# A change to a kernel

A Trainium2 kernel in raw Bass. Each change is traced through the code before it is run; then its result is given, and at the end why.

## The inputs

From the reference program:

~~~python
kernel_name = 'mk_xattn_ffn_d1_seqx_r4_f3a2e8'
~~~

The reference program's inputs, by name, type and shape:

~~~text
x: float32 [8, 256, 256]
ctx_1024: float32 [8, 256, 256]
mask_Bx1x1xS2_fk0: float32 [8, 1, 1, 256]
L0_xattn_Wq: float32 [256, 256]
L0_xattn_bq: float32 [256]
L0_xattn_Wk: float32 [256, 256]
L0_xattn_bk: float32 [256]
L0_xattn_Wv: float32 [256, 256]
L0_xattn_bv: float32 [256]
L0_xattn_Wo: float32 [256, 256]
L0_xattn_bo: float32 [256]
L0_ffn_w_gate: float32 [256, 8]
L0_ffn_c_fc: float32 [8, 256, 768]
L0_ffn_c_proj: float32 [8, 384, 256]
~~~

## The kernel

This version passes the check below. Parts that the changes do not touch are left out, as marked.

~~~python
from contextlib import ExitStack
import numpy as np
import concourse.bass as bass
from concourse import mybir
F32 = mybir.dt.float32
BF16 = mybir.dt.bfloat16
U32 = mybir.dt.uint32
I32 = mybir.dt.int32
ALU = mybir.AluOpType
ACT = mybir.ActivationFunctionType
AX = mybir.AxisListType
P = 128
B, S, D, H = 8, 256, 256, 16
# ... lines 14 to 18 left out
KC = D // P
FC = FF // P
UNITS = 16
NPROB = 6
QUAD = 4
EPS = 1e-5
MASK_BIG = -1e9
RW = D + 2
PAD_TOK = B * S
REGION = CAP + P
XROWS = E * REGION + 3 * P
SLOT_LOST = 1 << 17
MAXPAIR = (B * S * TOPK // P + E - 1 + 1) // 2
MAXBLK = 2 * MAXPAIR + 2
LATE = 4
AHEAD = 12
KNOWN = B - 2
PEELED = AHEAD
RESTBLK = MAXBLK - AHEAD
MATCH_K = (0, 1, 0)
MATCH_Q = (1, 0, 0)
ROWS3 = 3 * DH
KQ_LOADS = 9
R_MASK = 6 * DH
R_MAX = R_MASK + 3
R_END = R_MAX + 3
AT = {
    "CT": 0, "K": 1, "XT": 5, "Q": 7, "second K": 9, "second Q": 10,
    "lead": 7, "lead of 2": 0,
    "NM0": 11, "NM1": 2, "PF": 3, "V": 4, "WO": 6, "X2": 12, "LG": 13, "BO": 12,
    "values": 5,
# ... lines 50 to 56 stand in the diff
             ("LG", B - 1), ("PF", B - 1), ("CNT", B)]
MISC_PLAN = (("PF", -2), ("NM1", 0), ("WO", -1), ("V", 1), ("NM0", 1), ("X2", -1), ("LG", -1))
# ... lines 59 to 67 stand in the diff
def maxima_at(it, u):
    if it + 1 >= B:
        return ()
    if it > 0:
        return (u,)
    first = sum(FIRST_MAXIMA.get(w, 0) for w in range(u))
    return range(first, first + FIRST_MAXIMA.get(u, 0))
def projected(it):
    return (it + 2,) if it < B - 2 else ()
def start_unit(n):
    return UNITS * (n - 2) - (AT["lead of 2"] if n == 2 else AT["lead"])
def projected_at(it, unit, after):
    return [n for n in range(2, B) if start_unit(n) + after == UNITS * it + unit]
def second_at(it, unit, kind):
    return projected_at(it, unit, AT[kind])
def misc_at(it, unit):
# ... lines 84 to 89 stand in the diff
        pieces.append(("UNREAD", UNREAD[it, unit]))
    return pieces + [(kind, it + rel) for kind, rel in MISC_PLAN if unit == place(kind, it) and 0 <= it + rel]
MISC_ORDER = FIRST_MISC + [piece for it in ITERATIONS for u in range(UNITS) for piece in misc_at(it, u)] + TAIL_MISC
MISC_NO = {piece: k for k, piece in enumerate(MISC_ORDER)}
def by_chunk(ap):
    return ap.rearrange("p (c t) -> p c t", c=KC)
def later(t, least):
    return not isinstance(t, int) or t >= least
def program(nc, x, ctx_in, mask, Wq, bq, Wk, bk, Wv, bv, Wo, bo, w_gate, c_fc, c_proj, out):
    x_t = x.rearrange("b (t p) d -> b p t d", p=P)
    c_t = ctx_in.rearrange("b (t p) d -> b p t d", p=P)
    out_rows = out.rearrange("b s d -> (b s) d")
    out_t = out.rearrange("b (t p) d -> b p t d", p=P)
    slots = nc.dram_tensor("slots", (XROWS, RW), F32, kind="Internal").ap()
    mparts_d = nc.dram_tensor("mparts_d", (B, 3, S), BF16, kind="Internal").ap()
    kparts_d = [nc.dram_tensor(f"kparts_d{i}", (KC, P, 3, S), BF16, kind="Internal").ap() for i in range(2)]
    qparts_d = [nc.dram_tensor(f"qparts_d{i}", (KC, P, 3, S), BF16, kind="Internal").ap() for i in range(2)]
    with ExitStack() as es:
        def sb(name, shape, dt=F32):
            return es.enter_context(nc.sbuf_tensor(name, shape, dt))
        def sem(name):
            return es.enter_context(nc.semaphore(name))
        bank = [es.enter_context(nc.psum_tensor(f"bank{i}", [P, 512], F32)) for i in range(8)]
        MXB, STB, AVB, MISC = bank[0:2], bank[2:4], bank[4:6], bank[6:8]
        DIRECT = (bank[0], bank[1], bank[4], bank[5])
        X = sb("X", [P, NT, D])
        CX = sb("CX", [P, (3 * TB + 2 * TB) * D])
        C = CX[:, 0:3 * TB * D].rearrange("p (s d) -> p s d", d=D)
        XN = CX[:, 3 * TB * D:].rearrange("p (q t d) -> p q t d", q=2, t=TB)
        wq = sb("wq", [P, KC, D]); wk = sb("wk", [P, KC, D]); wv = sb("wv", [P, KC, D])
# ... lines 120 to 135 left out
        before = sb("before", [P, P]); ones = sb("ones", [P, P])
# ... lines 137 to 147 left out
        KF = sb("KF", [P, 2, KC * S]); QF = sb("QF", [P, 2, KC * S])
# ... lines 149 to 192 left out
        wk_in = sem("wk_in"); wv_in = sem("wv_in"); bob_in = sem("bob_in"); ones_in = sem("ones_in"); wq_in = sem("wq_in"); wrest_in = sem("wrest_in"); mask_in = sem("mask_in")
# ... lines 194 to 201 left out
        stats1 = sem("stats1"); bq4_ready = sem("bq4_ready")
# ... lines 203 to 234 left out
        EVACUATED = {"CT": ct_ready, "XT": xt_ready, "K": kf_ready, "Q": qf_ready, "V": v_ready,
                     "NM0": nmt_ready[0], "NM1": nmt_ready[1], "WO": xmid_ready, "X2": x2t_ready,
# ... lines 237 to 244 left out
        def normalize1(eng, n):
            q = n % 2
            eng.wait_ge(rs1_ready, n + 1)
            if n >= 1:
                eng.wait_ge(xn_ready, TB * n)
            if n >= 2:
                wait_misc(eng, "XT", n - 2)
            for t in range(TB):
                eng.tensor_scalar(XN[:, q, t, :], X[:, TB * n + t, :], mv1[:, n, t, 0:1], rs1[:, n, t:t + 1],
                                  ALU.subtract, ALU.mult).then_inc(xn_ready, 1)
# ... lines 255 to 263 left out
        def rest_of_keys(eng, n):
            first_rest(eng, n, KF, KP, KREST, kp0_ready, krest_ready, kp_ready)
        def rest_of_queries(eng, n):
            first_rest(eng, n, QF, QP, QREST, qp0_ready, qrest_ready, qp_ready)
        def last_of_keys(eng, n):
            last_part(eng, n, KP, KREST, kp1_ready, kp_ready)
        def last_of_queries(eng, n):
            last_part(eng, n, QP, QREST, qp1_ready, qp_ready)
        def split_keys(eng, n):
            rest_of_keys(eng, n)
            last_of_keys(eng, n)
        def split_queries(eng, n):
            rest_of_queries(eng, n)
            last_of_queries(eng, n)
        def split(eng, n):
            rest_of_keys(eng, n)
            rest_of_queries(eng, n)
            last_of_keys(eng, n)
            last_of_queries(eng, n)
        block = es.enter_context(nc.Block())
        @block.sync
        def _(sp):
            def load_context(n):
                if n >= 3:
                    wait_misc(sp, "CT", n - 3)
                r = n % 3
                sp.dma_start(C[:, TB * r:TB * (r + 1), :], c_t[n]).then_inc(c_in[n], 16)
            def load_rows(n):
                sp.dma_start(X[:, TB * n:TB * (n + 1), :], x_t[n]).then_inc(x_in[n], 16)
# ... lines 293 to 300 stand in the diff
            for i in range(3):
                sp.dma_start(KS[R_MAX:R_END, i], QS[R_MASK:R_MAX, 0]).then_inc(ones_in, 16)
                if i > 0:
                    sp.dma_start(QS[R_MASK:R_MAX, i], QS[R_MASK:R_MAX, 0]).then_inc(ones_in, 16)
            sp.wait_ge(mask_split, 1)
            sp.dma_start(mparts_d, mparts[:]).then_inc(mask_out, 16)
            load_rows(2)
            sp.dma_start(bob[:], bo.partition_broadcast(P)).then_inc(bob_in, 16)
            def load_output_weights(j):
                for i in range(2):
                    sp.dma_start(wo[32 * j + DH * i:32 * j + DH * (i + 1), :, :],
                                 Wo.rearrange("(i g j d) n -> j i d g n", i=2, g=2, d=DH)[j, i]).then_inc(wrest_in, 16)
                    sp.dma_start(bvc[32 * j + DH * i:32 * j + DH * (i + 1), :],
                                 bv.rearrange("(i g j d) -> j i d g", i=2, g=2, d=DH)[j, i],
                                 allow_slow_non_contiguous=True).then_inc(wrest_in, 16)
            def load_router():
                sp.dma_start(wg[:], w_gate.rearrange("(k p) e -> p k e", p=P), allow_slow_non_contiguous=True).then_inc(wrest_in, 16)
            def load_up(e):
                sp.dma_start(wf[:, e * KC * 2 * FF:(e + 1) * KC * 2 * FF].rearrange("p (k f) -> p k f", k=KC),
                             c_fc[e].rearrange("(k p) f -> p k f", p=P)).then_inc(we_in, 16)
            def write_parts(n, parts, ready, back, dram):
                sp.wait_ge(ready, n + 1)
                sp.dma_start(dram[n % 2].rearrange("c p j t -> p c (j t)"),
                             parts[:].rearrange("p c j t -> p c (j t)")).then_inc(back[n % 2], 16)
            def read_rows(n, dst, own, other, match, back, dram):
                sp.wait_ge(back[n % 2], 16 * (n // 2 + 1))
                sp.dma_start(dst[own:own + ROWS3],
                             dram[n % 2].rearrange("c (h d) j t -> (d j) (c h) t", d=DH)).then_inc(kq_in[n % 3], 16)
# ... lines 329 to 336 left out
            def max_rows(n, half):
                sp.wait_ge(nmt_ready[half], n + 1)
                if n >= 3:
                    sp.wait_ge(st_ready, UNITS * (n - 2))
                for j in range(3):
                    sp.dma_start(query_rows(n)[R_MAX + j:R_MAX + j + 1, 8 * half:8 * half + 8, :],
                                 NMT[8 * j:8 * j + 8, half, :]).then_inc(nm_in[half], 16)
            def load_weights(it):
                if it < E - LATE:
                    load_up(it)
                for e in range(E - LATE, E):
                    if late_after[e] == it - 1:
                        sp.wait_ge(st_ready, UNITS * it)
                        load_up(e)
                for e in {4: (4, 5), 5: (6, 7)}.get(it, (it,) if it < 4 else ()):
                    sp.dma_start(wp[:, e * FC * D:(e + 1) * FC * D].rearrange("p (k d) -> p k d", k=FC),
                                 c_proj[e].rearrange("(k p) d -> p k d", p=P)).then_inc(we_in, 16)
            def store_rows(n):
                sp.wait_ge(xmid_ready, n + 1)
                sp.dma_start(out_t[n], X[:, TB * n:TB * (n + 1), :]).then_inc(out_stored[n >= KNOWN], 16)
            def mask_rows(n):
                sp.dma_start(KS[R_MASK:R_MAX, n % 3, :, :],
                             mparts_d[n].unsqueeze(1).broadcast_to([3, H, S])).then_inc(kq_in[n % 3], 16)
            def write_keys(n):
                write_parts(n, KP, kp_ready, kd_out, kparts_d)
            def write_queries(n):
                write_parts(n, QP, qp_ready, qd_out, qparts_d)
            def read_keys(n):
                read_rows(n, KS[:, n % 3], ROWS3, 0, MATCH_K, kd_out, kparts_d)
            def read_queries(n):
                read_rows(n, query_rows(n), 0, ROWS3, MATCH_Q, qd_out, qparts_d)
            load_output_weights(0)
            sp.wait_ge(mask_out, 16)
            mask_rows(0)
            mask_rows(1)
            write_keys(0)
            load_output_weights(1)
# ... lines 374 to 391 stand in the diff
                    mask_rows(n)
                    sp.wait_ge(kq_in[(n - 2) % 3], KQ_LOADS * 16 * ((n - 2) // 3 + 1))
                    write_keys(n)
                    write_queries(n)
                    read_keys(n)
                    read_queries(n)
                    if n == B - 1:
# ... lines 399 to 408 stand in the diff
            def pad_expert(e):
                row = sp.value_load(pad_at[0:1, e:e + 1], min_val=0, max_val=XROWS - P)
                sp.dma_start(slots[bass.ds(row, P), :], pad_row[:]).then_inc(slots_padded, 16)
            def load_block(t, u):
                row = sp.value_load(table[0:1, 0, bass.ds(t, 1)], min_val=0, max_val=XROWS - P)
                if later(t, 2):
                    sp.wait_ge(tx_ready, t - 1)
                sp.dma_start(XG[:, u, :], slots[bass.ds(row, P), 0:D]).then_inc(xg_in[u], 16)
            def load_gates(t, u):
                row = sp.value_load(table[0:1, 0, bass.ds(t, 1)], min_val=0, max_val=XROWS - P)
                if later(t, 2):
                    sp.wait_ge(added[u], (t - u) * 8)
                sp.dma_start(GG[:, u, :], slots[bass.ds(row, P), D:RW]).then_inc(gg_in[u], 16)
            max_rows(B - 1, 1)
            load_weights(B - 1)
            sp.wait_ge(ahead_ready, 1)
            for i in range(2):
                sp.wait_ge(scattered[i], 16 * TB * TOPK * (KNOWN // 2))
            load_block(0, 0)
            load_block(1, 1)
            load_gates(0, 0)
            load_gates(1, 1)
            store_rows(B - 2)
            load_block(2, 0)
            load_block(3, 1)
            store_rows(B - 1)
            load_block(4, 0)
            load_gates(2, 0)
# ... lines 437 to 463 left out
        def _(pool):
# ... lines 465 to 469 left out
            def layernorm1(n):
                pool.wait_ge(stats1, TB * (n + 1))
# ... lines 472 to 501 left out
                scatter_begin(n)
                for t in range(TB):
                    scatter_rows(n, t)
            def rows_of_values(count):
                pool.wait_ge(av_done, count)
            def ones_rows():
                two = float(np.array([0x3F803F80], np.uint32).view(np.float32)[0])
                pool.memset(QS[R_MASK:P, 0].rearrange("p h s -> p (h s)").bitcast(F32), two).then_inc(qs_ones, 1)
                pool.wait_ge(qs_ones, 1)
            const(pool.memset(ident[:], 0.0))
            const(pool.affine_select(out=ident[:], in_=ident[:], compare_op=ALU.not_equal, fill=1.0,
                                     base=0, pattern=[[-1, P]], channel_multiplier=1))
            const(pool.memset(mhalf[:], -0.5))
            pool.memset(MK, 0.0).then_inc(mk_zero, 1)
            pool.wait_ge(mk_zero, 1)
            ones_rows()
            const(pool.memset(ones[:], 1.0))
            const(pool.affine_select(out=before[:], in_=ones[:], compare_op=ALU.is_gt, fill=0.0,
                                     base=0, pattern=[[1, P]], channel_multiplier=-1))
            layernorm1(0)
            const(pool.iota(iota_i[:, 0:E], [[1, E]], base=0, channel_multiplier=0))
            const(pool.iota(iota_i[:, 8:72], [[0, E], [P, E]], base=0, channel_multiplier=0))
            const(pool.iota(iota_i[:, 72:136], [[1, E], [-1, E]], base=0, channel_multiplier=0))
            const(pool.iota(iota_i[:, 136:136 + RESTBLK], [[1, RESTBLK]], base=0, channel_multiplier=0))
            const(pool.iota(iota_i[:, 192:192 + RESTBLK // 2], [[2, RESTBLK // 2]], base=0, channel_multiplier=0))
            const(pool.iota(iota_i[:, 212:212 + MAXBLK], [[16, MAXBLK // 2], [16, 2]], base=0, channel_multiplier=0))
            const(pool.iota(tok_no[:], [[P, NT]], base=0, channel_multiplier=1))
            const(pool.memset(pad_row[:, 0:D + 1], 0.0))
# ... lines 530 to 538 stand in the diff
                for n in projected(it):
                    split(pool, n)
                if it + 3 < B:
                    layernorm1(it + 3)
                    normalize1(pool, it + 3)
                if 0 <= it - 2:
                    scatter_begin(it - 2)
                    rows_of_values(UNITS // QUAD * it + 1)
                    scatter_rows(it - 2, 0)
                if 0 <= it - 1:
                    layernorm2(it - 1)
                if 0 <= it - 2:
                    rows_of_values(UNITS // QUAD * it + 2)
                    scatter_rows(it - 2, 1)
                if 0 <= it:
                    add_output_bias(it)
            add_output_bias(B - 1)
            scatter_begin(B - 3)
            rows_of_values(UNITS // QUAD * (B - 1))
            scatter_rows(B - 3, 0)
            rows_of_values(UNITS // QUAD * (B - 1) + 1)
            scatter_rows(B - 3, 1)
            layernorm2(B - 2)
            layernorm2(B - 1)
            no_row, last_row = pool.alloc_register("no_row"), pool.alloc_register("last_row")
            pool.reg_mov(no_row, 0)
            def add_block(t, u):
                if not later(t, 3):
# ... lines 567 to 596 left out
        def _(act):
# ... lines 598 to 607 left out
            def evacuate(kind, n):
                wait_misc(act, kind, n)
                src = misc_bank(kind, n)
                q = n % 2
                if kind in ("CT", "XT"):
                    dst, ready = (CTt, ct_ready) if kind == "CT" else (XTt, xt_ready)
                    if n >= 2:
                        wait_misc(act, "V" if kind == "CT" else "Q", n - 2)
                    act.activation(dst[:, q].rearrange("p c s -> p (c s)"), src[:], ACT.Copy).then_inc(ready, 1)
                elif kind in ("K", "Q"):
                    dst, bias, scale, done, ready = ((KF, bkc, 1.0, kp_ready, kf_ready) if kind == "K" else
                                                     (QF, bq4, 0.25, qp_ready, qf_ready))
                    if n >= 2:
                        act.wait_ge(done, n - 1)
                    if n == 0 and kind == "K":
                        act.wait_ge(bk_in, 16)
                    if n == 0 and kind == "Q":
                        act.wait_ge(bq4_ready, 1)
                    for c in range(KC):
                        ins = act.activation(dst[:, q, c * S:(c + 1) * S], src[:, c * S:(c + 1) * S], ACT.Identity,
                                             bias=bias[:, c:c + 1], scale=scale)
                        if n == 0 and kind == "Q" and c == 0:
                            ins.then_inc(q_half, 1)
                    ins.then_inc(ready, 1)
                elif kind in ("NM0", "NM1"):
                    half = int(kind[2])
                    if n >= 1:
                        act.wait_ge(nm_in[half], 48 * n)
                    act.activation(NMT[:, half, :], src[0:24, 0:S // 2].bitcast(BF16), ACT.Copy).then_inc(nmt_ready[half], 1)
                elif kind == "V":
                    if n >= 2:
                        act.wait_ge(av_done, UNITS // QUAD * (n - 1))
                    act.activation(VA[:, n % 2, :, :, 0:DH], src[:].rearrange("p (t h d) -> p t h d", t=TB, d=DH),
                                   ACT.Copy).then_inc(v_ready, 1)
                elif kind == "X2":
                    if n >= 1:
                        wait_misc(act, "LG", n - 1)
                    act.activation(X2T[:].rearrange("p c s -> p (c s)"), src[:], ACT.Copy).then_inc(x2t_ready, 1)
            def first_part(kind, n):
                q = n % 2
                full, parts, ready, copied, done = ((KF, KP, kf_ready, kd_out, kp0_ready) if kind == "K" else
# ... lines 649 to 664 left out
            def pad_tail():
                act.wait_ge(const_step, CONST_ALL)
                tail = slots[E * REGION:XROWS, :].rearrange("(n p) f -> p n f", p=P)
                act.dma_start(tail, pad_row[:].unsqueeze(1).broadcast_to([P, 3, RW])).then_inc(slots_padded, 16)
            def exponentials(n, u):
                s = UNITS * n + u
                act.wait_ge(st_ready, s + 1)
                if s >= NPROB:
                    act.wait_ge(av_done, (s - NPROB) // QUAD + 1)
                act.activation(PR[:, s % NPROB, :], STB[s % 2][:], ACT.Exp).then_inc(exp_done, 1)
            def router_exponentials(n):
                act.wait_ge(ls_ready, n + 1)
                if n >= 1:
                    act.wait_ge(gates_ready, n)
                act.activation(ex[:], ls[:], ACT.Exp).then_inc(ex_ready, 1)
            def second_of_keys(n):
                second_part(n, KP, KREST, krest_ready, kd_out, kp1_ready)
            def second_of_queries(n):
                second_part(n, QP, QREST, qrest_ready, qd_out, qp1_ready)
            evacuate("CT", 0)
            evacuate("K", 0)
            evacuate("XT", 0)
            first_part("K", 0)
            second_of_keys(0)
            evacuate("Q", 0)
            first_part("Q", 0)
            evacuate("CT", 1)
            evacuate("XT", 1)
# ... lines 693 to 708 stand in the diff
                        second_of_queries(n)
                    exponentials(it, u)
                    for n in second_at(it, u, "second K"):
                        second_of_keys(n)
                    for kind, n in misc_at(it, u):
                        if kind in ("CT", "XT", "K", "Q", "V", "NM0", "NM1", "X2"):
                            evacuate(kind, n)
                        if kind in ("K", "Q"):
                            first_part(kind, n)
                    if u == AT["copy rows"] and 0 <= it - 1:
                        copy_rows(it - 1)
                    if it == 1 and u == 2:
                        pad_tail()
                    if u == AT["gate exps"] and 0 <= it - 1:
                        router_exponentials(it - 1)
            for u in range(UNITS):
                exponentials(B - 1, u)
                for kind, n in misc_at(B - 1, u):
                    if kind == "NM1":
                        evacuate(kind, n)
            up_at = act.alloc_register("up_at")
            def copy_up(t, u):
                if later(t, 2):
                    act.wait_ge(h_ready, t - 1)
                act.reg_load(up_at, table[0:1, 1, bass.ds(t, 1)])
                off = act.snap(up_at, min_val=0, max_val=(E - 1) * KC * 2 * FF)
                act.activation(UP[u][:], wf[:, bass.ds(off, KC * 2 * FF)], ACT.Copy).then_inc(up_ready, 1)
            def silu(t, u):
# ... lines 737 to 746 left out
            evacuate("X2", B - 2)
# ... lines 748 to 753 left out
            evacuate("X2", B - 1)
# ... lines 755 to 770 left out
        def _(pe):
# ... lines 772 to 784 left out
            def misc(kind, n):
                q = n % 2
                if kind == "CT":
                    pe.wait_ge(c_in[n], 16)
                    transposes(lambda t, k: C[:, TB * (n % 3) + t, k * P:(k + 1) * P], kind, n)
                elif kind == "XT":
                    pe.wait_ge(xn_ready, TB * (n + 1))
                    transposes(lambda t, k: XN[:, q, t, k * P:(k + 1) * P], kind, n)
                elif kind in ("K", "Q"):
                    w, src, ready = (wk, CTt, ct_ready) if kind == "K" else (wq, XTt, xt_ready)
                    pe.wait_ge(ready, n + 1)
                    if n == 0 and kind == "K":
                        pe.wait_ge(wk_in, 16)
                    if n == 0 and kind == "Q":
                        pe.wait_ge(wq_in, 16)
# ... lines 800 to 813 left out
                elif kind == "V":
# ... lines 815 to 822 left out
                elif kind in ("NM0", "NM1"):
# ... lines 824 to 909 left out
                        slot_no = (s + TB * (j // 2) + c) % NPROB
                        ins = pe.matmul(AVB[quad // 2][32 * j:32 * j + 32, (quad % 2) * S:(quad % 2 + 1) * S],
                                        VA[:, n % 2, c, 4 * quad + j, :], PR[:, slot_no, (j % 2) * S:(j % 2 + 1) * S],
                                        start=c == 0, stop=c == 1)
                ins.then_inc(av_done, 1)
            def direct_maxima(c, t):
                first = GROUPS * (TB * c + t)
                if t == 0:
                    pe.wait_ge(qz_ready, 2 * (c + 1))
                if first == 0:
                    pe.wait_ge(kz_ready, 2)
                for i in range(2):
                    for g in range(GROUPS):
                        if i == 0 and first > 0:
                            pe.wait_ge(mx_reduced, first - GROUPS + g + 1)
                        rows = slice(2 * DH * g, 2 * DH * (g + 1))
                        ins = pe.matmul(DIRECT[g][:, i * S:(i + 1) * S], QZ[rows, i, c, t * P:(t + 1) * P], KZ[rows, i, c, :],
                                        start=True, stop=True)
                        if i == 1:
                            ins.then_inc(mx_ready, 1)
            def unread(count):
                for _ in range(count):
                    pe.matmul(STB[0][:, 0:P], ident[:], ident[:], start=True, stop=True)
            pe.wait_ge(const_step, CONST_IDENT)
            unread(8)
            misc("CT", 0)
            unread(6)
            misc("K", 0)
# ... lines 938 to 952 stand in the diff
                        row_max_logits(it + 1, w)
                    logits(it, u)
                    if u >= AT["values"] and (u - AT["values"]) % QUAD == 0:
                        values(it, (u - AT["values"]) // QUAD)
                    if u == AT["values"] % QUAD and 0 <= it - 1:
                        values(it - 1, UNITS // QUAD - 1)
                    for kind, n in misc_at(it, u):
                        misc(kind, n)
            def turn_rows(t, u):
                pe.wait_ge(xg_in[u], (t - u) * 8 + 16)
                if later(t, 1):
                    pe.wait_ge(txe_ready, t)
                for k in range(KC):
                    ins = pe.transpose(bank[0][:, k * P:(k + 1) * P], XG[:, u, k * P:(k + 1) * P], ident[:])
                ins.then_inc(tx_ready, 1)
            down_at = [pe.alloc_register("down_at0"), pe.alloc_register("down_at1")]
            def at(register, largest):
                return pe.snap(register, min_val=0, max_val=largest)
            def load_down_at(t, u):
                pe.reg_load(down_at[u], table[0:1, 2, bass.ds(t, 1)])
            def hidden(t, u):
                pe.wait_ge(up_ready, t + 1)
                pe.wait_ge(txe_ready, t + 1)
                if later(t, 2):
                    pe.wait_ge(hm_ready, t - 1)
                for g in range(2):
                    for c in range(FC):
                        for k in range(KC):
# ... lines 981 to 1007 left out
            misc("X2", B - 2)
            misc("WO", B - 1)
# ... lines 1010 to 1012 left out
            misc("LG", B - 2)
# ... lines 1014 to 1017 left out
            misc("PF", B - 2)
            down(1, 1)
            load_down_at(2, 0)
            misc("X2", B - 1)
            hidden(3, 1)
            turn_rows(4, 0)
            misc("LG", B - 1)
# ... lines 1025 to 1028 left out
            misc("PF", B - 1)
            misc("CNT", B)
# ... lines 1031 to 1042 left out
        def _(dve):
# ... lines 1044 to 1048 left out
            def stats1_of(n):
                dve.wait_ge(x_in[n], 16)
                if n >= 1:
                    dve.wait_ge(stats1, TB * n)
                for t in range(TB):
                    link(dve.bn_stats(bn1[:, t, :], X[:, TB * n + t, :]))
                for t in range(TB):
                    dve.bn_aggr(mv1[:, n, t, :], bn1[:, t, :]).then_inc(stats1, 1)
# ... lines 1057 to 1074 left out
                link(dve.tensor_reduce(own_head[:], own_part[:], AX.X, ALU.add))
                link(dve.tensor_reduce(mask_row[:], blocks[:, :, :, 0], AX.X, ALU.add))
                dve.tensor_scalar(mask_row[:], mask_row[:], MASK_BIG, None, ALU.mult).then_inc(heads_ready, 1)
                dve.wait_ge(heads_ready, 1)
            def keys_by_head():
                dve.wait_ge(kf_ready, 1)
                dve.wait_ge(mk_in, 32)
                for i in range(2):
                    dve.scalar_tensor_tensor(out=KZ[:, i], in0=by_chunk(KF[:, 0, :]), scalar=own_head[:, i:i + 1],
                                             in1=MK[:, i, :].unsqueeze(1).broadcast_to([P, KC, S]),
                                             op0=ALU.mult, op1=ALU.add).then_inc(kz_ready, 1)
            def queries_by_head(c):
                dve.wait_ge(qf_ready if c else q_half, 1)
                for i in range(2):
                    dve.tensor_scalar(QZ[:, i, c, :], QF[:, 0, c * S:(c + 1) * S], own_head[:, i:i + 1],
                                      mask_row[:, 1 - i:2 - i], ALU.mult, ALU.add).then_inc(qz_ready, 1)
            dve.wait_ge(const_step, CONST_IDENT)
            head_columns()
            dve.wait_ge(mask_in, 16)
            link(dve.tensor_scalar(mres[:], maskrow[:], MASK_BIG, None, ALU.mult))
            link(dve.tensor_copy(mparts[:, 0, :], mres[:]))
            link(dve.tensor_tensor(mres2[:], mres[:], mparts[:, 0, :], ALU.subtract))
            link(dve.tensor_copy(mparts[:, 1, :], mres2[:]))
            dve.tensor_tensor(mparts[:, 2, :], mres2[:], mparts[:, 1, :], ALU.subtract).then_inc(mask_split, 1)
            dve.wait_ge(mask_split, 1)
            stats1_of(0)
            normalize1(dve, 0)
            stats1_of(1)
# ... lines 1103 to 1111 stand in the diff
                dve.wait_ge(mx_ready, m + 1)
                dve.tensor_reduce(NEG[:, n % 2, t, 2 * hp:2 * hp + 2],
                                  MXB[m % 2][:].rearrange("p (i s) -> p i s", i=2), AX.X, ALU.max,
                                  negate=True).then_inc(mx_reduced, 1)
            def reduce_direct(c, t):
                for g in range(GROUPS):
                    m, hp = GROUPS * (TB * c + t) + g, GROUPS * c + g
                    dve.wait_ge(mx_ready, m + 1)
                    dve.tensor_reduce(NEG[:, 0, t, 2 * hp:2 * hp + 2],
                                      DIRECT[g][:].rearrange("p (i s) -> p i s", i=2), AX.X, ALU.max,
                                      negate=True).then_inc(mx_reduced, 1)
            def split_max(n, half):
                neg = NEG[:, n % 2, :, 8 * half:8 * half + 8]
                dve.wait_ge(mx_reduced, UNITS * n + 8 * (half + 1))
                if n >= 1:
                    wait_misc(dve, f"NM{half}", n - 1)
                if n >= 1 or half == 1:
                    dve.wait_ge(neg_split[1 - half], n + half)
                link(dve.tensor_copy(NMS[:, half, :, 0, :], neg))
                link(dve.tensor_tensor(NR[:], neg, NMS[:, half, :, 0, :], ALU.subtract))
                link(dve.tensor_copy(NMS[:, half, :, 1, :], NR[:]))
                dve.tensor_tensor(NMS[:, half, :, 2, :], NR[:], NMS[:, half, :, 1, :], ALU.subtract).then_inc(neg_split[half], 1)
            def normalize_product(n, i):
                dve.wait_ge(av_done, UNITS // QUAD * n + 2 * (i + 1))
                dve.transpose(AVT[:].rearrange("p b c -> p (b c)"), AVB[i][:]).then_inc(av_taken, 1)
                dve.wait_ge(av_taken, 2 * n + i + 1)
                link(dve.reciprocal(RSUM[:], AVT[:, :, DH]))
                link(dve.tensor_tensor(AVN[:, :, i, :], AVT[:, :, 0:DH],
# ... lines 1140 to 1213 left out
            def blocks_table(incl, weight, first, n, extra, done):
# ... lines 1215 to 1227 left out
                link(dve.tensor_scalar(table[:, 0, first:first + n], at, float(P), None, ALU.mult))
                link(dve.tensor_scalar(table[:, 1, first:first + n], bcl[:, 0:n], float(KC * 2 * FF), None, ALU.mult))
                link(dve.memset(btmp2[:, 0:1], 0.0))
                link(dve.tensor_tensor(btmp2[:, 1:n], bcl[:, 1:n], bcl[:, 0:n - 1], ALU.is_equal))
                link(dve.scalar_tensor_tensor(out=table[:, 3, first:first + n], in0=btmp2[:, 0:n], scalar=-16.0,
                                              in1=other16[:, first:first + n], op0=ALU.mult, op1=ALU.add))
                dve.tensor_scalar(table[:, 2, first:first + n], bcl[:, 0:n], float(FC * D), None, ALU.mult).then_inc(done, 1)
# ... lines 1235 to 1253 left out
                link(dve.tensor_reduce(nblk[:], cmp8[:], AX.X, ALU.add))
                link(dve.tensor_tensor(full[:], nblk[:], taken[:, 0:E], ALU.subtract))
                running(incl[:], full[:])
                link(dve.tensor_tensor(more[:], taken[:, 1:E + 1], taken[:, 0:E], ALU.subtract))
                link(dve.tensor_tensor(weight8[:], full[:], more[:], ALU.subtract))
            def rest_table():
                blocks_table(incl[:], weight8[:], AHEAD, RESTBLK, taken[:, 0:1], rest_ready)
            def rest_pairs():
                dve.wait_ge(rest_ready, 1)
                link(dve.tensor_scalar(pcmp[:], pair_lim[:], incl[:, E - 1:E], None, ALU.is_lt))
                link(dve.tensor_reduce(pcnt[:], pcmp[:], AX.X, ALU.add))
                link(dve.tensor_scalar(npairs[:, 0:1], pcnt[:], float(AHEAD // 2), None, ALU.add))
                dve.tensor_scalar(npairs[:, 1:2], pcnt[:], 2.0, float(AHEAD - 2), ALU.mult, ALU.add).then_inc(table_ready, 1)
                dve.wait_ge(table_ready, 1)
            reduce_direct(0, 0)
            reduce_direct(0, 1)
            split_max(0, 0)
            reduce_direct(1, 0)
            reduce_direct(1, 1)
            dve.memset(VA[:, :, :, :, DH:32], 1.0).then_inc(va_ones, 1)
            dve.wait_ge(const_step, CONST_ALL)
            dve.tensor_copy(beforeb[:], before[:]).then_inc(dve_const, 1)
            dve.tensor_copy(onesb[:], ones[:]).then_inc(dve_const, 1)
            dve.tensor_copy(expert_no[:], iota_i[:, 0:E]).then_inc(dve_const, 1)
            dve.tensor_copy(blk_lim[:].rearrange("p a b -> p (a b)"), iota_i[:, 8:72]).then_inc(dve_const, 1)
            dve.tensor_scalar(tri[:].rearrange("p a b -> p (a b)"), iota_i[:, 72:136], 0.0, None, ALU.is_ge).then_inc(dve_const, 1)
            dve.tensor_copy(blk_no[:], iota_i[:, 136:136 + RESTBLK]).then_inc(dve_const, 1)
            dve.tensor_copy(pair_lim[:], iota_i[:, 192:192 + RESTBLK // 2]).then_inc(dve_const, 1)
            dve.tensor_copy(other16[:], iota_i[:, 212:212 + MAXBLK]).then_inc(dve_const, 1)
# ... lines 1283 to 1289 stand in the diff
                        reduce_max(it + 1, w)
                    if u == AT["split 1"]:
                        split_max(it, 1)
                    if u == AT["gates"] and 0 <= it - 2:
                        route_gates(it - 2)
                    if u == AT["product 1"] and 0 <= it - 1:
                        normalize_product(it - 1, 1)
                    if u == AT["turn"] and 0 <= it - 1:
                        turn_product(it - 1)
                    if u == AT["slots"] and 0 <= it - 2:
                        route_slots(it - 2)
                    if u == place("split 0", it):
                        split_max(it + 1, 0)
                    if u == AT["residual"] and 0 <= it - 1:
                        residual(it - 1)
                    if u == AT["stats2"] and 0 <= it - 1:
# ... lines 1306 to 1311 stand in the diff
                        bias_columns()
                    if u == AT["BO"] and it == 0:
                        total_bias()
                    if u == AT["product 0"]:
                        normalize_product(it, 0)
                    if u == AT["choice"] and 0 <= it - 1:
                        route_choice(it - 1)
                    if u == AT["counted"] and 0 <= it - 1:
                        route_counted(it - 1)
            split_max(B - 1, 1)
            route_gates(B - 3)
            route_slots(B - 3)
            normalize_product(B - 2, 1)
            turn_product(B - 2)
            ahead_table()
            residual(B - 2)
            normalize_product(B - 1, 0)
            stats2_of(B - 2)
            def rows_copy(t, u):
                dve.wait_ge(tx_ready, t + 1)
                if later(t, 2):
                    dve.wait_ge(h_ready, t - 1)
                dve.tensor_copy(XTG[:, u].rearrange("p k t -> p (k t)"), bank[0][:, 0:D]).then_inc(txe_ready, 1)
            def gated(t, u):
                dve.wait_ge(sg_ready, t + 1)
                dve.wait_ge(h_ready, t + 1)
                if later(t, 2):
                    dve.wait_ge(y_ready, t - 1)
# ... lines 1340 to 1394 left out
def kernel(**inputs):
# ... lines 1396 to 1399 left out
    for name in INPUTS:
        a = np.ascontiguousarray(inputs[name])
        arrays[f"in_{name}"] = a
        args.append(nc.dram_tensor(f"in_{name}", a.shape, mybir.dt.from_np(a.dtype), kind="ExternalInput").ap())
# ... lines 1404 to 1407 left out
~~~

## The check

Each version is built for the chip and then run in the instruction-level simulator with its race detector on. The run must end, and the outputs must be finite and agree with the reference within bounds. A version can fail by a data race, a semaphore race, a deadlock, NaN or inf, wrong values, a read of memory that it has not written, or a refusal by the build. The simulator fills memory that was never written with NaN and refuses most reads of bytes that still belong to an earlier tile.

## Change 1, to the kernel above

~~~diff
--- before.py
+++ after.py
@@ -50,7 +50,7 @@
     "copy rows": 12, "gate exps": 15,
     "split 0": 9, "split 1": 0, "product 0": 13, "product 1": 2, "turn": 3, "slots": 5,
     "residual": 7, "stats2": 8, "stats1": 11, "normalize2": 10, "choice": 14, "counted": 15,
-    "gates": 1, "bias": 11,
+    "gates": 1, "bias": 11, "first V": 2, "stats1 of 3": 3,
 }
 LAST_MISC = {0: [("PF", B - 3)], 1: [("NM1", B - 1)], 3: [("CNT", KNOWN)], 6: [("WO", B - 2)]}
 TAIL_MISC = [("X2", B - 2), ("WO", B - 1), ("LG", B - 2), ("PF", B - 2), ("X2", B - 1),
@@ -59,9 +59,9 @@
 PROJECTION = ("CT", "XT", "Q", "K")
 UNREAD = {(B - 3, 9): 0, (B - 3, 11): 1, (B - 2, 0): 2, (B - 2, 9): 3, (B - 2, 11): 4}
 ITERATIONS = range(B)
-FIRST_MISC = [("CT", 0), ("K", 0), ("XT", 0), ("Q", 0), ("CT", 1), ("XT", 1), ("K", 1), ("Q", 1), ("NM0", 0), ("V", 0)]
+FIRST_MISC = [("CT", 0), ("K", 0), ("XT", 0), ("Q", 0), ("CT", 1), ("XT", 1), ("K", 1), ("NM0", 0), ("Q", 1)]
 AT_FIRST = {"NM0": 13, "split 0": 11, "stats1": 15}
-FIRST_MAXIMA = {5: 1, 6: 1, 7: 2, 8: 1, 9: 2, 10: 1, 11: 1, 12: 2, 13: 1, 14: 2, 15: 2}
+FIRST_MAXIMA = {6: 1, 7: 2, 8: 2, 9: 1, 10: 2, 11: 1, 12: 2, 13: 1, 14: 2, 15: 2}
 GROUPS = 4
 def place(kind, it):
     return AT_FIRST.get(kind, AT[kind]) if it == 0 else AT[kind]
@@ -84,6 +84,8 @@
     if it == B - 1:
         return LAST_MISC.get(unit, [])
     pieces = [(kind, n) for kind in PROJECTION for n in projected_at(it, unit, AT[kind])]
+    if it == 0 and unit == AT["first V"]:
+        pieces.append(("V", 0))
     if it == 0 and unit == AT["BO"]:
         pieces.append(("BO", 0))
     if (it, unit) in UNREAD:
@@ -293,8 +295,8 @@
             load_context(0)
             load_rows(0)
             sp.dma_start(wk[:], Wk.rearrange("(k p) n -> p k n", p=P)).then_inc(wk_in, 16)
+            sp.dma_start(wq[:], Wq.rearrange("(k p) n -> p k n", p=P)).then_inc(wq_in, 16)
             load_rows(1)
-            sp.dma_start(wq[:], Wq.rearrange("(k p) n -> p k n", p=P)).then_inc(wq_in, 16)
             load_context(1)
             sp.dma_start(wv[:], Wv.rearrange("(k p) n -> p k n", p=P)).then_inc(wv_in, 16)
             sp.wait_ge(qs_ones, 1)
@@ -374,18 +376,21 @@
             write_queries(0)
             read_keys(0)
             read_queries(0)
+            load_output_weights(2)
             write_keys(1)
             load_context(2)
+            load_rows(3)
+            load_output_weights(3)
             write_queries(1)
             read_keys(1)
-            load_output_weights(2)
             read_queries(1)
-            load_rows(3)
-            load_output_weights(3)
+            max_rows(0, 1)
+            load_rows(4)
             load_router()
             load_context(3)
             for it in ITERATIONS[:-1]:
-                max_rows(it, 1)
+                if it > 0:
+                    max_rows(it, 1)
                 for n in projected(it):
                     if n >= 3:
                         sp.wait_ge(st_ready, UNITS * (n - 2))
@@ -399,10 +404,10 @@
                         sp.dma_start(QLAST[R_MASK:R_MAX], QS[R_MASK:R_MAX, 0]).then_inc(kq_in[n % 3], 16)
                 if 0 <= it - 1:
                     store_rows(it - 1)
+                max_rows(it + 1, 0)
                 if it == 0:
-                    for m in range(4, B):
+                    for m in range(5, B):
                         load_rows(m)
-                max_rows(it + 1, 0)
                 if it + 4 < B:
                     load_context(it + 4)
                 load_weights(it)
@@ -530,9 +535,10 @@
             const(pool.iota(pad_row[:, D + 1:D + 2].bitcast(U32), [[0, 1]], base=PAD_TOK, channel_multiplier=0))
             assert const.n == CONST_ALL
             layernorm1(1)
-            split_keys(pool, 0)
+            last_of_keys(pool, 0)
             split_queries(pool, 0)
-            split(pool, 1)
+            split_keys(pool, 1)
+            split_queries(pool, 1)
             layernorm1(2)
             normalize1(pool, 2)
             for it in ITERATIONS[:-1]:
@@ -693,16 +699,15 @@
             second_of_queries(0)
             evacuate("K", 1)
             first_part("K", 1)
-            evacuate("Q", 1)
-            second_of_keys(1)
             evacuate("NM0", 0)
             act.wait_ge(nmt_ready[0], 1)
             for j in range(3):
                 act.dma_start(query_rows(0)[R_MAX + j:R_MAX + j + 1, 0:8, :],
                               NMT[8 * j:8 * j + 8, 0, :]).then_inc(nm_in[0], 16)
+            second_of_keys(1)
+            evacuate("Q", 1)
             first_part("Q", 1)
             second_of_queries(1)
-            evacuate("V", 0)
             for it in ITERATIONS[:-1]:
                 for u in range(UNITS):
                     for n in second_at(it, u, "second Q"):
@@ -938,15 +943,15 @@
             misc("XT", 0)
             misc("Q", 0)
             misc("CT", 1)
+            unread(8)
+            direct_maxima(0, 0)
             misc("XT", 1)
-            direct_maxima(0, 0)
+            direct_maxima(0, 1)
             misc("K", 1)
-            direct_maxima(0, 1)
-            misc("Q", 1)
             direct_maxima(1, 0)
             misc("NM0", 0)
+            misc("Q", 1)
             direct_maxima(1, 1)
-            misc("V", 0)
             for it in ITERATIONS:
                 for u in range(UNITS):
                     for w in maxima_at(it, u):
@@ -1103,9 +1108,10 @@
             dve.wait_ge(bq_in, 16)
             dve.tensor_scalar(bq4[:], bqc[:], 0.25, None, ALU.mult).then_inc(bq4_ready, 1)
             keys_by_head()
-            normalize1(dve, 1)
+            rest_of_keys(dve, 0)
             queries_by_head(0)
             queries_by_head(1)
+            normalize1(dve, 1)
             def reduce_max(n, u):
                 m = UNITS * n + u
                 hp, t = u // 2, u % 2
@@ -1283,7 +1289,6 @@
             dve.memset(chosen[:, 0, 0, :], 0.0).then_inc(dve_const, 1)
             dve.wait_ge(dve_const, DVE_CONSTS)
             stats1_of(2)
-            stats1_of(3)
             for it in ITERATIONS[:-1]:
                 for u in range(UNITS):
                     for w in maxima_at(it, u):
@@ -1306,6 +1311,8 @@
                         stats2_of(it - 1)
                     if u == AT["normalize2"] and 0 <= it - 1:
                         normalize2(it - 1)
+                    if it == 0 and u == AT["stats1 of 3"]:
+                        stats1_of(3)
                     if u == place("stats1", it) and it + 4 < B:
                         stats1_of(it + 4)
                     if u == AT["bias"] and it == 0:
~~~

### Trace

1. Hunks in order.
- AT gains "first V": 2 and "stats1 of 3": 3.
- FIRST_MISC drops ("V", 0) and puts ("NM0", 0) before ("Q", 1). FIRST_MAXIMA is redistributed.
- misc_at appends ("V", 0) at iteration 0, unit 2.
- SP: the wq load goes ahead of rows 1. Output weights 2 and 3 and rows 3 move up. max_rows(0, 1) and rows 4 leave the loop. max_rows(it + 1, 0) moves ahead of rows 5 to 7.
- Pool: last_of_keys(0) replaces split_keys(0); split(1) becomes keys and then queries.
- ACT: NM0 and its DMAs precede second_of_keys(1) and Q 1; the prologue evacuate("V", 0) goes.
- PE: unread(8) is added, direct_maxima and misc pieces are interleaved differently, and the prologue misc("V", 0) goes.
- DVE: rest_of_keys(dve, 0) is added, normalize1(1) follows queries_by_head, and stats1_of(3) moves to unit 3.

2. FIRST_MAXIMA. For 6 to 15 the counts are 1, 2, 2, 1, 2, 1, 2, 1, 2, 2, which sum to 16. UNITS is 16, so maxima_at(0, u) covers w = 0..15 once. PE and DVE both call it, so their orders agree. "split 0" in iteration 0 is at unit 11; the counts through unit 11 are 1+2+2+1+2+1 = 9, and split_max(1, 0) needs 8 reductions of n = 1. The maxima loop precedes the split within the unit, so this is met.

3. Order of FIRST_MISC against both engines. PE prologue: CT0, K0, XT0, Q0, CT1, XT1, K1, NM0, Q1. ACT evacuations: CT0, K0, XT0, Q0, CT1, XT1, K1, NM0, Q1. Both equal the nine entries, numbers 0 to 8, so each piece has one number on both sides.

4. Does the prologue itself close a cycle? DVE rest_of_keys(0) goes through first_rest with kp0_ready, which comes from ACT first_part("K", 0) after evacuate("XT", 0). XT 0 needs xn_ready 2 from normalize1(dve, 0), earlier on DVE. ACT second_of_keys(0) takes krest_ready, now from DVE after keys_by_head, which needs kf_ready (already raised by ACT) and mk_in (its DMA is on an unseen line). evacuate("Q", 0) then feeds qf_ready to queries_by_head. PE direct_maxima(0, 0) waits for qz_ready 2 and kz_ready 2. After that DVE runs normalize1(1) and PE misc("XT", 1) gets xn_ready 4. On the printed waits this chain is acyclic. The bodies of first_rest and last_part are left out.

5. NM0 ahead of Q1. split_max(0, 0) waits for mx_reduced 8, supplied by reduce_direct(0, 0) and (0, 1), four each. PE issues both direct_maxima(0, ·) and (1, 0) before misc("NM0", 0), and (1, 0) needs at most 8 reductions. No ring here.

6. SP: max_rows(0, 1) blocks on nmt_ready[1] >= 1, which is ACT's NM1 of n = 0. place("NM1", 0) is 2, so it is evacuated in iteration 0, unit 2. What stands behind it on SP is rows 4, the router, context 3 and the loop. CT 3 is first needed at start_unit(3) = 16 - 7 = 9, unit 9, so nothing before unit 2 needs a DMA behind this wait. Rows 3, needed by stats1_of(3) at unit 3, are issued before it.

7. The moved V 0. Who waits for it? values(0, 0) is at unit 5, after unit 2. Another consumer is printed in evacuate: for kind CT, "if n >= 2: wait_misc(act, "V" if kind == "CT" else "Q", n - 2)". CTt is double-buffered by n % 2, so evacuating CT 2 into CTt[:, 0] waits until PE's V 0 has read CTt[:, 0].

8. When is CT 2 evacuated? start_unit(2) = 16 * 0 - AT["lead of 2"] = 0. projected_at(0, 0, AT["CT"] = 0) gives n = 2, so CT 2 is at iteration 0, unit 0. K 2 is at 0 + AT["K"] = 1, unit 1. V 0 is at unit 2. Continuing MISC_ORDER: CT 2 is number 9, K 2 number 10, V 0 number 11 and NM1 0 after it.

9. Follow ACT. In unit 0, exponentials(0, 0) needs st_ready 1, given by logits(0, 0). Then misc_at(0, 0) yields CT 2. evacuate first has wait_misc(act, "CT", 2), satisfied by PE's unit 0 transposes, since context 2 is loaded before SP's blocking wait. Then wait_misc(act, "V", 0) stops ACT until PE has done number 11.

10. Follow PE. Unit 0: logits(0, 0), then misc("CT", 2). Unit 1: logits(0, 1), then misc("K", 2), whose branch reads "pe.wait_ge(ready, n + 1)" with ready = ct_ready, so ct_ready >= 3. ct_ready is incremented once per CT evacuation; CT 0 and CT 1 give 2. The third is the activation that ACT has not reached. misc("V", 0) stands behind this wait in PE's stream, at unit 2.

11. Can anything break the ring? The removed evacuate("V", 0) and misc("V", 0) were the only earlier issues, and no printed line issues V 0 before unit 2. The Trainium skill's PSUM page says MATMULs start and complete in program order, and its TensorE page allows only LDWEIGHTS to be pulled ahead, so V 0's matmuls cannot pass K 2's wait. The body of wait_misc is left out; its call sites and MISC_NO fit a wait for PE's completion of the named piece, and the same call at the top of evacuate must mean this for the data to be valid. If it counts per bank, number 11 shares parity with number 9 but is still the later count, so it stays unmet.

12. The iteration 0 maxima do not matter here: maxima_at(0, 0) and maxima_at(0, 1) are empty, and the ring closes with or without them. Pool and DVE issue no misc piece and cannot raise ct_ready. NM1 0 is never evacuated either, so SP's max_rows(0, 1) stays blocked.

13. Weighing. ACT at CT 2 needs PE's V 0, PE's V 0 stands behind K 2, and K 2 needs ACT's CT 2. The ring rests on printed constants 0, 1 and 2 and holds on every schedule. No earlier race or bad read showed in the prologue, although some helpers are unseen. The forecast is that the run stops in iteration 0 and never ends.

Verdict before the run: it deadlocks (chance of passing: 3 in 100).

### Result

The version deadlocked.

~~~text
DeadlockException: Deadlock detected!
simulate(): machine quiescent with 16 timeline(s) still parked — deadlock:
  core 0 I-1076: parked on SemWait { wait: SyncWait { sync_type: semaphore, id: 153, ant_name: Some("kp0_ready"), wait_mode: sem_ge_imm, wait_value: Some(3), wait_reg: None }, receive_overhead_ns: 8 }
  core 0 I-119: parked on SemWait { wait: SyncWait { sync_type: semaphore, id: 173, ant_name: Some("nmt_ready1"), wait_mode: sem_ge_imm, wait_value: Some(1), wait_reg: None }, receive_overhead_ns: 0 }
  core 0 I-1667: parked on SemWait { wait: SyncWait { sync_type: semaphore, id: 145, ant_name: Some("misc_ready"), wait_mode: sem_ge_imm, wait_value: Some(12), wait_reg: None }, receive_overhead_ns: 8 }
  core 0 I-2699: parked on SemWait { wait: SyncWait { sync_type: semaphore, id: 146, ant_name: Some("ct_ready"), wait_mode: sem_ge_imm, wait_value: Some(3), wait_reg: None }, receive_overhead_ns: 12 }
  core 0 I-5019: parked on SemWait { wait: SyncWait { sync_type: semaphore, id: 168, ant_name: Some("mx_ready"), wait_mode: sem_ge_imm, wait_value: Some(17), wait_reg: None }, receive_overhead_ns: 7 }
[cut]
~~~

## Trying a fix

Steps 7 to 11 found it: ACT's misc_ready 12 is V 0, number 11; PE's ct_ready 3 is K 2's wait. Pool's kp0_ready 3 and SP's nmt_ready1 1 follow. V 0 must precede K 2, so unit 0 serves. The message is cut.

~~~diff
--- before.py
+++ after.py
@@ -51,5 +51,5 @@
     "split 0": 9, "split 1": 0, "product 0": 13, "product 1": 2, "turn": 3, "slots": 5,
     "residual": 7, "stats2": 8, "stats1": 11, "normalize2": 10, "choice": 14, "counted": 15,
-    "gates": 1, "bias": 11, "first V": 2, "stats1 of 3": 3,
+    "gates": 1, "bias": 11, "first V": 0, "stats1 of 3": 3,
 }
 LAST_MISC = {0: [("PF", B - 3)], 1: [("NM1", B - 1)], 3: [("CNT", KNOWN)], 6: [("WO", B - 2)]}
~~~

In unit 0, PE issues CT 2 and then V 0 without needing ct_ready 3, so ACT can evacuate CT 2 and V 0 before K 2 needs its data. The numbers become CT 2 at 9, V 0 at 10, K 2 at 11; NM1 0 stays at 12. Values still start at unit 5. V 0's bank likely needs only Q 1's evacuation, from the prologue. The main risk is a later fault in the moved DMAs or normalizations that the deadlock hid. Chance of passing: 88 in 100.

The patched version passed the check.

The run passed, so the ring is gone and no later fault showed in the simulator; the patched version was not run on a chip. The patch cures the fault. It gives up V 0's delay from unit 0 to unit 2 but keeps V 0 out of the prologue. Unit 1 would not serve as written, since the append puts V 0 behind K 2. That V 0's bank needs only Q 1's evacuation remains a guess at left-out lines.

## Why change 1 failed

The rule comes from the code: a semaphore wait can be met only by an increment that does not itself stand behind that wait.

Before the change, the prologues issued V 0 ahead of the whole loop, so CT 2's reuse of `CTt[:, 0]` did not wait for work behind K 2.

The waits are real semaphore instructions, and the Trainium skill's TensorE page lets only LDWEIGHTS be pulled ahead, so by the code a chip would hang too (not run).

The trace in hindsight. The forecast of a deadlock was right, by the right cause. Steps 7 to 10 decided it, and they hold. Recounted: `FIRST_MAXIMA` sums to 16 and gives 9 through unit 11.

Step 11 inferred the unprinted body of `wait_misc`; the parked `misc_ready` >= 12 supports one running count and settles its per-bank doubt. The parked `nmt_ready1` >= 1 agrees with steps 6 and 12. Step 4 left `first_rest` and `last_part` unseen; the pass of the patched version, whose prologue is the same, shows no fault there in the simulator.

To carry over. When a piece of work moves later in a fixed issue order, list the waits that name its completion, such as the reuse of a double-buffered tile. Then check that no wait standing before the piece on its own engine depends on the instruction so held back.
